# A change to a kernel

A Trainium2 kernel in raw Bass. Each change is traced through the code before it is run; then its result is given, and at the end why.

## The inputs

From the reference program:

~~~python
kernel_name = 'mk_conv_preact_d2_conv_nchw64_r2_66e8d2'
~~~

The reference program's inputs, by name, type and shape:

~~~text
x: float32 [16, 32, 64, 64]
L0_conv_w: float32 [32, 32, 3, 3]
L0_conv_b: float32 [32]
L0_conv_w_child: float32 [32, 32, 3, 3]
L0_conv_b_child: float32 [32]
L0_conv_gate: float32 [1]
L1_conv_dictionary: float32 [512, 256]
~~~

## The kernel

This version passes the check below. Parts that the changes do not touch are left out, as marked.

~~~python
import numpy as np
# ... lines 2 to 7 stand in the diff
ALU = mybir.AluOpType
ACT = mybir.ActivationFunctionType
AX = mybir.AxisListType
def build_program(nc, x_in, w_in, b_in, wc_in, bc_in, gate_in, dict_in, out):
    IMAGES, C, H, W = x_in.shape
    P = 128
    ATOM_DIM, ATOMS = dict_in.shape
    PATCH = 4
    GR = H // PATCH
    PIX = GR * W
    PAD_W = W + 2
    STEPS = 5
    SLOTS = 2
    PAIR = 2
    GROUPS = IMAGES // PAIR
    RING = SLOTS * PAIR
    KEPT = 12
    TILES = 4
    CHUNKS = ATOMS // P
    TAPS = 9
    HALF = PIX // 2
    PATCHES = PIX // PATCH
# ... lines 30 to 33 left out
    NORM_EPS = 1e-10
    JUNK = 3
# ... lines 36 to 45 stand in the diff
        def sb(name, shape, dt=F32):
            return ctx.enter_context(nc.sbuf_tensor(name, shape, dt))
        def sem(name):
            return ctx.enter_context(nc.semaphore(name))
        gram_dram = nc.dram_tensor("gram", [ATOMS, ATOMS], F32, kind="Internal").ap()
        coef_dram = nc.dram_tensor("coef", [IMAGES * PLACES, 1], F32, kind="Internal").ap()
        ident = sb("ident", [P, P])
        same_channel = sb("same_channel", [P, P])
        center = sb("center", [P, P])
        ones = sb("ones", [P, P])
# ... lines 56 to 66 left out
        d_t = sb("d_t", [P, CHUNKS, PATCH, P])
# ... lines 68 to 72 left out
        gn = sb("gn", [P, 12, SLOTS * 2 * PAIR])
        x1 = sb("x1", [P, KEPT, PATCH, PATCHES])
# ... lines 75 to 105 left out
        coef_t = [sb(f"coef_t{m}", [P, CHUNKS, PATCHES]) for m in range(RING)]
# ... lines 107 to 110 left out
        d_tmp = x1[:, KEPT - 1, :, :]
        d_norm = x1[:, KEPT - 2, :, :]
        gram = coef_t[0][:, :, :]
        zeros = sb("zeros", [P, CHUNKS * PATCHES])[:, :]
# ... lines 115 to 119 left out
        conv_ps = ctx.enter_context(nc.psum_tensor("conv_ps", [P, 2, HALF], F32))
        back_ps = [ctx.enter_context(nc.psum_tensor(f"back_ps{b}", [P, 2, PATCHES], F32)) for b in range(2)]
# ... lines 122 to 128 stand in the diff
        w_loaded = sem("w_loaded")
        d_loaded = sem("d_loaded")
        pads_zero = sem("pads_zero")
        w_sum_ready = sem("w_sum_ready")
        w_sum_ps = sem("w_sum_ps")
# ... lines 134 to 139 stand in the diff
        d_ready = sem("d_ready")
        d_t_ps = sem("d_t_ps")
        d_t_done = sem("d_t_done")
        gram_ps = sem("gram_ps")
        gram_sb_done = sem("gram_sb_done")
        gram_stored = sem("gram_stored")
        xa_loaded = [sem(f"xa_loaded{m}") for m in range(RING)]
        xb_loaded = [sem(f"xb_loaded{m}") for m in range(RING)]
# ... lines 148 to 150 left out
        sums_done = sem("sums_done")
        var_ready = sem("var_ready")
        root_done = sem("root_done")
# ... lines 154 to 159 left out
        x1_done = sem("x1_done")
# ... lines 161 to 170 left out
        scattered = [sem(f"scattered{m}") for m in range(RING)]
        coef_loaded = [sem(f"coef_loaded{m}") for m in range(RING)]
        tail_row_ready = sem("tail_row_ready")
        tail_row_ps = sem("tail_row_ps")
        tail_coef = sem("tail_coef")
        recon_ps = sem("recon_ps")
        y_done = sem("y_done")
        y_stored = [sem(f"y_stored{b}") for b in range(2)]
        dve_step = sem("dve_step")
# ... lines 180 to 194 stand in the diff
                                                     xa[inner, m, 0:1], xb[inner, m, GR - 1:GR])]
        @block.sync
        def _(sp):
            def rows_of(image, q):
                return image[:, q:H:PATCH, :]
            def channels(q):
                return slice(q * C, (q + 1) * C)
            def load_a(n):
                for q in range(PATCH):
                    down = q // (PATCH - 1)
                    sp.dma_start(xa[channels(q), n % RING, down:GR + down, 1:W + 1], rows_of(x_in[n], q)
                                 ).then_inc(xa_loaded[n % RING], 16)
            def load_b(n):
                for q in range(PATCH):
                    up = q // (PATCH - 1)
                    sp.dma_start(xb[channels(q), n % RING, 0:GR - up, 1:W + 1], rows_of(x_in[n], q + 1)
                                 ).then_inc(xb_loaded[n % RING], 16)
            def load_after(n):
                if n < IMAGES:
                    sp.wait_ge(conv_done, 2 * (n - RING) + 2)
                    load_a(n)
                    load_b(n)
            def for_all_groups(t):
                return t.rearrange("(a o) n -> a o n", a=1).to_broadcast([PATCH, C, t.shape[1]])
            def store_zeros(g):
                if g < LAST:
                    places = coef_dram[2 * g * PLACES:2 * (g + 1) * PLACES, :]
                    sp.dma_start(places.rearrange("(i p n) a -> p i (n a)", i=PAIR, p=P),
# ... lines 223 to 228 stand in the diff
                places = coef_dram[n * PLACES:(n + 1) * PLACES, :]
# ... lines 230 to 235 stand in the diff
                                 ).then_inc(y_stored[n % 2], 16)
            sp.dma_start(gate[:, 0:1], gate_in.rearrange("(a b) -> a b", a=1).to_broadcast([P, 1])).then_inc(gate_loaded, 16)
            for i, (w_d, b_d) in enumerate([(w_in, b_in), (wc_in, bc_in)]):
# ... lines 239 to 246 left out
            d_view = dict_in.rearrange("(c r x) a -> r c (x a)", r=PATCH, x=PATCH)
            for q in range(PATCH):
# ... lines 249 to 252 left out
            load_after(4)
            load_after(5)
# ... lines 255 to 285 stand in the diff
        @block.gpsimd
        def _(pool):
            n = 0
            def step(ins):
                nonlocal n
                n += 1
                ins.then_inc(pool_step, 1)
                pool.wait_ge(pool_step, n)
            step(nc.gpsimd.memset(ident[:, :], 0.0))
# ... lines 295 to 312 left out
            pool.sem_inc(const_done, 1)
            def gather(g, k):
                s, r = g % 2, g // 2
                pool.wait_ge(idx_ready[s], (STEPS - 1) * r + k + 1)
                for t in range(TILES):
                    pool.indirect_dma_start(out=rows[s][:, k, t, :], out_offset=None, in_=gram_dram[:, :],
# ... lines 319 to 324 stand in the diff
                for i in range(first, last):
                    t, j = divmod(i, STEPS)
                    pool.indirect_dma_start(out=coef_dram[:, :],
# ... lines 328 to 345 stand in the diff
                return nc.tensor.matmul(dst, lhs, rhs, start=start, stop=stop, skip_group_check=skip)
# ... lines 347 to 352 stand in the diff
                    col = columns(yg, 1)
                    mm(dst[:, :, col], same_channel[:, :], sum_1[:, yg % 2, 0:2, :], True, False, True)
                    last = mm(dst[:, 0, col], same_channel[:, :], sum_1[:, yg % 2, 2, :], False, True, True)
                    first = False
                if xg is not None:
                    pe.wait_ge(x_stats, 2 * PAIR * (xg + 1))
                    last = mm(dst[:, :, columns(xg, 0)], same_channel[:, :], sum_x[:, xg % 2, :, :], first, True, True)
                last.then_inc(sums_ps, 1)
                sums_asked += 1
            def transpose_atoms():
                pe.wait_ge(d_ready, 1)
                for k in range(CHUNKS):
                    for c in range(PATCH):
                        last = nc.tensor.transpose(back_ps[k][:, c // 2, c % 2 * P:(c % 2 + 1) * P],
                                                   d_sb[:, c, k * P:(k + 1) * P], ident[:, :])
                last.then_inc(d_t_ps, 1)
            def gram_matrix():
                for k in range(CHUNKS):
                    for c in range(PATCH):
# ... lines 372 to 377 stand in the diff
                pe.wait_ge(w_mid_ready, n // PAIR + 1)
                for b in range(2):
                    if n > 0:
                        pe.wait_ge(x1_done, 2 * n - 1 + b)
                    if b == 1:
                        pe.wait_ge(sums_done, sums_asked)
                    for i, kx in enumerate((0, 2, 1)):
                        wk = w_mid[:, m, :] if kx == 1 else w_taps[:, kx, :]
                        rows_ = slice(b * GR // 2, (b + 1) * GR // 2)
                        for half, src in enumerate((xa[:, m], xb[:, m])):
                            part = slice(half * P // 2, (half + 1) * P // 2)
# ... lines 389 to 400 stand in the diff
                    for c in range(PATCH):
                        last = mm(h[s][:, t, :], zt[:, c, :], d_sb[:, c, :], t % 2 == 0 and c == 0, c == PATCH - 1, True)
                    if t % 2:
                        last.then_inc(h_ready[s], 1)
            def update(g, k):
                s, r = g % 2, g // 2
                for t in range(TILES):
                    pe.wait_ge(rows_in[s][t], 16 * ((STEPS - 1) * r + k + 1))
                    pe.wait_ge(diag_ready[s], TILES * ((STEPS - 1) * r + k) + t + 1)
                    for j in range(k + 1):
                        last = mm(h[s][:, t, :], diag[s][:, t, j, :], rows[s][:, j, t, :], False, j == k, True)
                    if t % 2:
                        last.then_inc(h_ready[s], 1)
            def tail_transposes(m):
                for t in range(2):
                    pe.wait_ge(tail_row_ready, 2 * m + t + 1)
                    for k in range(CHUNKS):
# ... lines 418 to 493 stand in the diff
            nc.scalar.activation(gate[:, 1:2], gate[:, 0:1], ACT.Sigmoid).then_inc(gate_done, 1)
# ... lines 495 to 500 stand in the diff
                    use = 2 * n + i
                    if use >= 3:
                        act.wait_ge(x_stats, use - 2)
                    nc.scalar.activation(unread[:, use % 3], xa[:, m, :, 1:W + 1], func,
                                         accum_out=sum_x[:, m // PAIR, i, m % PAIR:m % PAIR + 1]).then_inc(x_stats, 1)
            sums_taken = 0
# ... lines 507 to 525 stand in the diff
                act.wait_ge(xb_loaded[m], 16 * PATCH * (n // RING + 1))
                bias, scale = gn[:, 9, col:col + 1], gn[:, 8, col:col + 1]
                for part in image_parts(m)[every - 1::every]:
                    n_part = part.shape[0]
# ... lines 530 to 535 stand in the diff
                    act.wait_ge(recon_ps, 2 * (n - KEPT) + 2)
                for b in range(2):
                    act.wait_ge(conv_done, 2 * n + 1 + b)
                    nc.scalar.activation(x1[:, n % KEPT, :, b * P:(b + 1) * P].rearrange("p c n -> p n c"),
                                         conv_ps[:, b, :].rearrange("p (n c) -> p n c", c=PATCH), ACT.Identity,
# ... lines 541 to 556 stand in the diff
                    if b == 0 and r + k > 0:
                        act.wait_ge(h_read[s], STEPS * r + k)
                    nc.scalar.activation(score[s][:, 2 * b:2 * b + 2, :], h[s][:, 2 * b:2 * b + 2, :], ACT.Abs
                                         ).then_inc(score_ready[s], 1)
            def diags(g, k):
                s, r = g % 2, g // 2
                act.wait_ge(dx_ready[s], (STEPS - 1) * r + k + 1)
                if r + k > 0:
                    act.wait_ge(h_ready[s], 2 * (STEPS * r + k) + 2)
                for t in range(TILES):
# ... lines 567 to 579 stand in the diff
                                     ).then_inc(tail_coef, 1)
            act.sem_inc(y_done, 2)
            act.wait_ge(pads_zero, 1)
# ... lines 583 to 606 stand in the diff
                last = nc.scalar.activation(d_t[:, k, :, :].rearrange("p c n -> p (c n)"),
# ... lines 608 to 693 stand in the diff
            n = 0
            def step(ins):
                nonlocal n
                n += 1
                ins.then_inc(dve_step, 1)
                return n
# ... lines 700 to 713 left out
            dve.sem_inc(pads_zero, 1)
# ... lines 715 to 724 left out
            def together(*parts):
                parts = list(parts)
                while parts:
                    for part in list(parts):
                        if next(part, parts) is parts:
# ... lines 730 to 732 left out
            def run(*parts):
                for _ in together(*parts):
                    pass
            vars_made = 0
# ... lines 737 to 745 stand in the diff
                c = step(v.tensor_tensor(gn[:, 3, col], gn[:, 2, col], gn[:, 3, col], ALU.subtract))
                yield
                after(c)
# ... lines 749 to 757 stand in the diff
                c = step(v.tensor_tensor(gn[:, 6, col], gn[:, 6, col], gn[:, 4, col], ALU.mult))
                yield
                after(c)
                c = step(v.tensor_tensor(gn[:, 7, col], gn[:, 5, col], gn[:, 6, col], ALU.add))
                yield
                after(c)
                c = step(v.tensor_scalar(gn[:, 7, col], gn[:, 7, col], 0.5, None, ALU.mult))
# ... lines 765 to 776 left out
                if yg is not None:
                    dve.sem_inc(y_params, 1)
                if xg is not None:
                    dve.sem_inc(x_params, 1)
# ... lines 781 to 786 left out
                    dve.sem_inc(w_mid_ready, 1)
            picked_g = [0, 0]
            picked_h = [0, 0]
            def all_picked(s):
                after(picked_h[s])
                dve.sem_inc(h_read[s], 1)
            def scan(g, k, other=iter(()), read=None):
                s, r = g % 2, g // 2
                first = []
# ... lines 796 to 809 left out
            def select(g, k):
# ... lines 811 to 837 left out
                if k < STEPS - 1:
                    dve.sem_inc(idx_ready[s], 1)
                elif g == LAST:
                    step(v.tensor_copy(idx_last[:, :], idx_u[s][:, k, :]))
                else:
# ... lines 843 to 845 left out
                    first = first_place[s][:, :].rearrange("p (t a) -> p t a", a=1).to_broadcast([P, TILES, STEPS])
# ... lines 847 to 888 left out
            def solve(g, k):
# ... lines 890 to 929 left out
                if k < STEPS - 1:
                    dve.sem_inc(dx_ready[s], 1)
# ... lines 932 to 935 left out
                else:
# ... lines 937 to 939 left out
                    dve.sem_inc(x_last_ready[s], 1)
# ... lines 941 to 943 left out
            dve.sem_inc(w_sum_ready, 1)
# ... lines 945 to 974 left out
            dve.sem_inc(w_ready, 1)
            dve.wait_ge(const_done, 1)
            run(variance(None, 0))
            for m in range(1, RING):
                half = first_place[m // 2][:, 2 * (m % 2):2 * (m % 2) + 2]
                step(v.tensor_scalar(half, half, float(m * PLACES), None, ALU.add))
            run(norm_params(None, 0))
            def apply_norm_x(m):
                dve.wait_ge(xb_loaded[m], 16 * PATCH)
# ... lines 984 to 988 left out
                dve.sem_inc(x_normed_dve, 1)
            apply_norm_x(0)
            apply_norm_x(1)
            dve.wait_ge(d_sq_ps, 1)
            step(v.tensor_copy(d_norm[:, 0, :], back_ps[0][:, 0, :]))
            sync()
            dve.sem_inc(d_nrm, 1)
# ... lines 996 to 1006 left out
            for c in range(PATCH):
                step(v.tensor_tensor(d_sb[:, c, :], d_sb[:, c, :], d_norm[:, 2, :], ALU.mult))
            sync()
            dve.sem_inc(d_ready, 1)
            dve.wait_ge(x1_done, 4)
            c = step(v.scalar_tensor_tensor(out=z[:, 1, :, :], in0=x1[:, 1, :, :], scalar=1.0, in1=x1[:, 1, :, :],
# ... lines 1013 to 1027 stand in the diff
            sync()
            for k in range(CHUNKS):
                step(v.scalar_tensor_tensor(out=gram[:, k, k * P:(k + 1) * P], in0=ident[:, :], scalar=DIAG_EPS,
                                            in1=gram[:, k, k * P:(k + 1) * P], op0=ALU.mult, op1=ALU.add))
            sync()
            dve.sem_inc(gram_sb_done, 1)
            nothing = iter(())
            pending, read = nothing, None
# ... lines 1036 to 1064 stand in the diff
                                                 None, ALU.is_equal))
            sync()
            x_tail = x_neg[LAST % 2]
            for m in range(PAIR):
# ... lines 1069 to 1079 left out
                for t in (2 * m, 2 * m + 1):
                    after(done[t])
                    dve.sem_inc(tail_row_ready, 1)
# ... lines 1083 to 1098 left out
~~~

## The check

Each version is built for the chip and then run in the instruction-level simulator with its race detector on. The run must end, and the outputs must be finite and agree with the reference within bounds. A version can fail by a data race, a semaphore race, a deadlock, NaN or inf, wrong values, a read of memory that it has not written, or a refusal by the build. The simulator fills memory that was never written with NaN and refuses most reads of bytes that still belong to an earlier tile.

## Change 1, to the kernel above

~~~diff
--- before.py
+++ after.py
@@ -2,6 +2,7 @@
 import concourse.bass as bass
 import concourse.mybir as mybir
 from contextlib import ExitStack
+from itertools import chain
 F32 = mybir.dt.float32
 BF16 = mybir.dt.bfloat16
 U32 = mybir.dt.uint32
@@ -36,10 +37,10 @@
     MASKED = 3
     even = [(g, k) for g in range(0, GROUPS, 2) for k in range(STEPS)]
     odd = [(g, k) for g in range(1, GROUPS, 2) for k in range(STEPS)]
-    ORDER = even[0:2]
-    for i in range(len(odd) - 2):
-        ORDER += [even[i + 2], odd[i]]
-    ORDER += odd[len(odd) - 2:]
+    ORDER = even[0:1]
+    for i in range(len(odd) - 1):
+        ORDER += [even[i + 1], odd[i]]
+    ORDER += odd[len(odd) - 1:]
     LAST = GROUPS - 1
     ctx = ExitStack()
     with ctx:
@@ -122,7 +123,7 @@
         def sums_view(bank):
             return bank.rearrange("p (i c) -> p i c", i=2)
         sums_conv = sums_view(conv_ps[:, 1, 0:16])
-        sums_h = [sums_view(h[s][:, TILES - 1, 0:16]) for s in range(2)]
+        sums_h = sums_view(h[0][:, TILES - 1, 0:16])
         tail_ps = [conv_ps[:, b, :].rearrange("p (k n) -> p k n", k=CHUNKS) for b in range(2)]
         const_done = sem("const_done")
         gate_loaded = sem("gate_loaded")
@@ -134,6 +135,7 @@
         gate_done = sem("gate_done")
         w_ready = sem("w_ready")
         d_sq = sem("d_sq")
+        d_added = sem("d_added")
         d_sq_ps = sem("d_sq_ps")
         d_nrm = sem("d_nrm")
         d_root = sem("d_root")
@@ -180,15 +182,16 @@
         pool_step = sem("pool_step")
         block = ctx.enter_context(nc.Block())
         def columns(g, which):
-            first = 2 * PAIR * (g % 2) + PAIR * which
+            first = 2 * PAIR * ((g + which) % 2) + PAIR * which
             return slice(first, first + PAIR)
         def sums_of(yg, xg):
             if yg is None:
-                return [columns(xg, 0)]
+                return columns(xg, 0)
             if xg is None:
-                return [columns(yg, 1)]
-            first = 2 * PAIR * (yg % 2)
-            return [slice(first, first + 2 * PAIR)]
+                return columns(yg, 1)
+            return slice(columns(xg, 0).start, columns(yg, 1).stop)
+        def group(g):
+            return g if 0 <= g < GROUPS else None
         def image_parts(m):
             inner = slice(0, (PATCH - 1) * C)
             return [part[:, :, 1:W + 1] for part in (xa[:, m, 1:GR], xb[:, m, 0:GR - 1],
@@ -223,6 +226,8 @@
                                  zeros.rearrange("p (a n) -> p a n", a=1).to_broadcast([P, PAIR, CHUNKS * PATCHES])
                                  ).then_inc(zeros_stored[g % 2], 16)
             def load_coef(n):
+                if n < 0:
+                    return
                 sp.wait_ge(scattered[n % RING], 16 * 2 * STEPS * (n // RING + 1))
                 if n >= RING:
                     sp.wait_ge(recon_ps, 2 * (n - RING) + 2)
@@ -230,6 +235,8 @@
                 sp.dma_start(coef_t[n % RING][:, :, :], places.rearrange("(k p n) a -> p k (n a)", k=CHUNKS, p=P)
                              ).then_inc(coef_loaded[n % RING], 16)
             def store(n):
+                if n < 0:
+                    return
                 sp.wait_ge(y_done, 2 * n + 4)
                 for q in range(PATCH):
                     sp.dma_start(rows_of(out[n], q), y[channels(q), n % 2, :].rearrange("p (g w) -> p g w", w=W)
@@ -255,31 +262,40 @@
             sp.wait_ge(gram_sb_done, 1)
             sp.dma_start(gram_dram.rearrange("(k p) a -> p k a", p=P), gram[:, :, :]).then_inc(gram_stored, 16)
             sp.wait_ge(pads_zero, 1)
+            load_after(6)
             store_zeros(0)
-            load_after(6)
+            load_after(7)
             store_zeros(1)
-            load_after(7)
             for g, k in ORDER:
-                front, back = g + 2, g - 3
-                if k == 0:
-                    load_after(2 * front + RING)
-                    if back >= 0:
-                        store(2 * back)
-                    store_zeros(g + 2)
-                elif k == 1:
-                    load_after(2 * front + 1 + RING)
-                    if back >= 0:
-                        store(2 * back + 1)
-                    if g >= 2:
+                if g % 2 == 0:
+                    if k == 0:
+                        store(2 * (g - 3))
+                        load_after(2 * (g + 4))
+                    elif k == 1:
                         load_coef(2 * (g - 2))
-                elif k == 2 and g == LAST:
-                    store(2 * (g - 2))
-                    store(2 * (g - 2) + 1)
-                elif k == 3 and g == LAST:
-                    load_coef(2 * (g - 1))
-                elif k == 4 and g >= 1:
-                    load_coef(2 * (g - 1) + 1)
-            for n in range(IMAGES - 4, IMAGES):
+                    elif k == 3:
+                        load_after(2 * (g + 5))
+                        load_coef(2 * (g - 2) + 1)
+                    elif k == 4:
+                        load_after(2 * (g + 5) + 1)
+                        store(2 * (g - 2) + 1)
+                        load_coef(2 * (g - 1))
+                        store_zeros(g + 2)
+                else:
+                    if k == 0:
+                        load_after(2 * (g + 3) + 1)
+                    elif k == 1:
+                        store(2 * (g - 4) + 1)
+                        store_zeros(g + 2)
+                    elif k == 2:
+                        store(2 * (g - 3))
+                    elif k == 3:
+                        load_coef(2 * (g - 2) + 1)
+            store(2 * (LAST - 2))
+            load_coef(2 * (LAST - 1))
+            store(2 * (LAST - 2) + 1)
+            load_coef(2 * (LAST - 1) + 1)
+            for n in range(2 * (LAST - 1), IMAGES):
                 store(n)
             for b in range(2):
                 sp.wait_ge(y_stored[b], 16 * PATCH * IMAGES // 2)
@@ -319,6 +335,8 @@
                                             in_offset=bass.IndirectOffsetOnAxis(ap=idx_u[s][:, k, t:t + 1], axis=0)
                                             ).then_inc(rows_in[s][t], 16)
             def scatter(g, first, last):
+                if g < 0:
+                    return
                 s, r = g % 2, g // 2
                 pool.wait_ge(x_last_ready[s], r + 1)
                 pool.wait_ge(zeros_stored[s], 16 * (r + 1))
@@ -328,18 +346,35 @@
                                             out_offset=bass.IndirectOffsetOnAxis(ap=place[s][:, t, j:j + 1], axis=0),
                                             in_=x_last[s][:, t, j:j + 1], in_offset=None
                                             ).then_inc(scattered[2 * s + t // 2], 16)
+            pool.wait_ge(d_sq, 1)
+            for c in range(1, PATCH):
+                step(nc.gpsimd.tensor_tensor(d_tmp[:, 0, :], d_tmp[:, 0, :], d_tmp[:, c, :], ALU.add))
+            pool.sem_inc(d_added, 1)
             pool.wait_ge(gram_stored, 16)
             for g, k in ORDER:
                 if k < STEPS - 1:
                     gather(g, k)
-                if k == 1 and g >= 2:
-                    scatter(g - 2, 8, 11)
-                elif k == 2 and g >= 1:
-                    scatter(g - 1, 0, 4)
-                elif k == 3 and g >= 1:
-                    scatter(g - 1, 4, 8 if g < LAST else TILES * STEPS)
-                elif k == 4 and 1 <= g < LAST:
-                    scatter(g - 1, 11, TILES * STEPS)
+                if g % 2 == 0:
+                    if k == 0:
+                        scatter(g - 2, 0, 7)
+                    elif k == 2:
+                        scatter(g - 2, 17, 19)
+                    elif k == 3:
+                        scatter(g - 1, 5, 9)
+                    elif k == 4:
+                        scatter(g - 1, 15, TILES * STEPS)
+                else:
+                    if k == 0:
+                        scatter(g - 3, 13, 17)
+                    elif k == 1:
+                        scatter(g - 3, 19, TILES * STEPS)
+                        scatter(g - 2, 0, 5)
+                    elif k == 2:
+                        scatter(g - 2, 9, 15)
+                    elif k == 3 and g == LAST:
+                        scatter(g - 1, 0, TILES * STEPS)
+                    elif k == 4 and g < LAST:
+                        scatter(g - 1, 7, 13)
         @block.tensor
         def _(pe):
             def mm(dst, lhs, rhs, start, stop, skip=False):
@@ -347,6 +382,8 @@
             sums_asked = 0
             def sums(yg, xg, dst=sums_conv):
                 nonlocal sums_asked
+                if yg is None and xg is None:
+                    return
                 first = True
                 if yg is not None:
                     pe.wait_ge(y_stats, PAIR * (yg + 1))
@@ -372,6 +409,8 @@
                         last = mm(h[1][:, 2 * k, :], d_sb[:, c, k * P:(k + 1) * P], d_sb[:, c, :], c == 0, c == PATCH - 1)
                 last.then_inc(gram_ps, 1)
             def conv(n):
+                if n >= IMAGES:
+                    return
                 m = n % RING
                 pe.wait_ge(x_normed, n + 1)
                 pe.wait_ge(x_normed_dve, min(n + 1, PAIR))
@@ -389,12 +428,14 @@
                             last = mm(conv_ps[part, b, :], wk[:, part], src[:, rows_, kx:kx + W], i == 0, i == 2, True)
                     last.then_inc(conv_done, 1)
             def correlate(g):
+                if g >= GROUPS:
+                    return
                 s, r = g % 2, g // 2
                 pe.wait_ge(z_done, PAIR * (g + 1))
                 if r > 0:
                     pe.wait_ge(h_read[s], STEPS * r)
                 else:
-                    pe.wait_ge(sums_done, 2 if s == 0 else 4)
+                    pe.wait_ge(sums_done, 3)
                     pe.wait_ge(gram_sb_done, s)
                 for t in range(TILES):
                     zt = z[:, PAIR * s + t // 2, :, t % 2 * P:(t % 2 + 1) * P]
@@ -418,76 +459,84 @@
                         last = nc.tensor.transpose(tail_ps[m][:, k, t * P:(t + 1) * P],
                                                    tail_row[:, 2 * m + t, k * P:(k + 1) * P], ident[:, :])
                 last.then_inc(tail_row_ps, 1)
-            def reconstruct(n):
-                for q, half in enumerate((1, 0)):
-                    pe.wait_ge(y_done, 2 * n + q + 1)
-                    for c2 in range(2):
-                        mm(back_ps[half][:, c2, :], ident[:, :], x1[:, n % KEPT, 2 * half + c2, :], c2 == 0, False, True)
-                    if q == 0:
-                        if n < PAIR * LAST:
-                            pe.wait_ge(coef_loaded[n % RING], 16 * (n // RING + 1))
-                        else:
-                            pe.wait_ge(tail_coef, n - PAIR * LAST + 1)
-                    for c2 in range(2):
-                        for k in range(CHUNKS):
-                            last = mm(back_ps[half][:, c2, :], d_t[:, k, 2 * half + c2, :], coef_t[n % RING][:, k, :], False,
-                                      k == CHUNKS - 1, True)
-                    last.then_inc(recon_ps, 1)
+            def reconstruct(n, q):
+                if n < 0:
+                    return
+                half = 1 - q
+                pe.wait_ge(y_done, 2 * n + q + 1)
+                for c2 in range(2):
+                    mm(back_ps[half][:, c2, :], ident[:, :], x1[:, n % KEPT, 2 * half + c2, :], c2 == 0, False, True)
+                if n < PAIR * LAST:
+                    pe.wait_ge(coef_loaded[n % RING], 16 * (n // RING + 1))
+                else:
+                    pe.wait_ge(tail_coef, n - PAIR * LAST + 1)
+                for c2 in range(2):
+                    for k in range(CHUNKS):
+                        last = mm(back_ps[half][:, c2, :], d_t[:, k, 2 * half + c2, :], coef_t[n % RING][:, k, :], False,
+                                  k == CHUNKS - 1, True)
+                last.then_inc(recon_ps, 1)
             pe.wait_ge(const_done, 1)
             pe.wait_ge(w_sum_ready, 1)
             mm(conv_ps[:, 0, 0:2], ones[:, :], w_sum[:, :], True, True).then_inc(w_sum_ps, 1)
             sums(None, 0)
-            pe.wait_ge(d_sq, 1)
-            for c in range(PATCH):
-                last = mm(back_ps[0][:, 0, :], ones[:, :], d_tmp[:, c, :], c == 0, c == PATCH - 1)
-            last.then_inc(d_sq_ps, 1)
             pe.wait_ge(w_ready, 1)
             conv(0)
+            pe.wait_ge(d_added, 1)
+            mm(back_ps[0][:, 0, :], ones[:, :], d_tmp[:, 0, :], True, True).then_inc(d_sq_ps, 1)
             conv(1)
-            sums(None, 1, sums_h[0])
             transpose_atoms()
+            gram_matrix()
             sums(0, None)
-            gram_matrix()
+            sums(None, 1, sums_h)
             correlate(0)
             conv(2)
-            pe.wait_ge(gram_sb_done, 1)
-            sums(None, 2, sums_h[1])
             conv(3)
             pe.wait_ge(d_t_done, 1)
             for g, k in ORDER:
-                front, back = g + 2, g - 3
                 if k < STEPS - 1:
                     update(g, k)
-                if k == 0:
-                    if g == 0:
-                        sums(1, None)
-                    elif g < LAST:
-                        sums(g + 1, g + 3 if g + 3 < GROUPS else None)
-                    if front < GROUPS:
-                        conv(2 * front)
-                    if back >= 0:
-                        reconstruct(2 * back)
-                elif k == 1:
-                    if front < GROUPS:
-                        conv(2 * front + 1)
-                    if back >= 0:
-                        reconstruct(2 * back + 1)
-                    if g == 0:
-                        correlate(1)
-                        pe.wait_ge(x1_done, 2 * (2 * front + 1) + 2)
-                        sums(None, 3)
-                elif k == 2 and g == LAST:
-                    reconstruct(2 * (g - 2))
-                    reconstruct(2 * (g - 2) + 1)
-                elif k == 3 and g == LAST:
-                    reconstruct(2 * (g - 1))
-                    reconstruct(2 * (g - 1) + 1)
-                elif k == 4 and front < GROUPS:
-                    correlate(front)
+                if g % 2 == 0:
+                    if k == 0:
+                        reconstruct(2 * (g - 3), 0)
+                        reconstruct(2 * (g - 3), 1)
+                        if g == 0:
+                            sums(1, 2)
+                        conv(2 * (g + 2))
+                        if g == 0:
+                            correlate(1)
+                            pe.wait_ge(x1_done, 2 * (2 * (g + 2)) + 2)
+                            sums(None, 3)
+                    elif k == 3:
+                        reconstruct(2 * (g - 2), 0)
+                    elif k == 4:
+                        correlate(g + 2)
+                        sums(group(g + 3), group(g + 4))
+                        reconstruct(2 * (g - 2) + 1, 0)
+                        reconstruct(2 * (g - 2) + 1, 1)
+                else:
+                    if k == 0:
+                        reconstruct(2 * (g - 4) + 1, 0)
+                        conv(2 * (g + 1) + 1)
+                    elif k == 1:
+                        reconstruct(2 * (g - 4) + 1, 1)
+                        sums(group(g + 1), None)
+                        conv(2 * (g + 2))
+                    elif k == 2:
+                        reconstruct(2 * (g - 3), 1)
+                        conv(2 * (g + 2) + 1)
+                    elif k == 4:
+                        correlate(g + 2)
+                        if g + 4 < GROUPS:
+                            pe.wait_ge(x1_done, 2 * (2 * (g + 3)) + 2)
+                            sums(None, g + 4)
+            for n in range(PAIR * (LAST - 2), PAIR * LAST):
+                for q in range(2):
+                    reconstruct(n, q)
             for m in range(PAIR):
                 tail_transposes(m)
-            for m in range(PAIR):
-                reconstruct(PAIR * LAST + m)
+            for n in range(PAIR * LAST, IMAGES):
+                for q in range(2):
+                    reconstruct(n, q)
         @block.scalar
         def _(act):
             act.wait_ge(gate_loaded, 16)
@@ -495,6 +544,8 @@
             act.wait_ge(gate_done, 1)
             nc.scalar.activation(gate[:, 2:3], gate[:, 1:2], ACT.Sqrt)
             def x_statistics(n):
+                if n >= IMAGES:
+                    return
                 m = n % RING
                 act.wait_ge(xa_loaded[m], 16 * PATCH * (n // RING + 1))
                 for i, func in enumerate((ACT.Copy, ACT.Square)):
@@ -507,19 +558,23 @@
             roots_taken = 0
             def copy_sums(yg, xg, src=sums_conv):
                 nonlocal sums_taken
+                if yg is None and xg is None:
+                    return
                 sums_taken += 1
                 act.wait_ge(sums_ps, sums_taken)
-                for col in sums_of(yg, xg):
-                    last = nc.scalar.activation(gn[:, 1:3, col], src[:, :, col], ACT.Copy, scale=1.0 / (H * W))
-                last.then_inc(sums_done, 1)
+                col = sums_of(yg, xg)
+                nc.scalar.activation(gn[:, 1:3, col], src[:, :, col], ACT.Copy, scale=1.0 / (H * W)).then_inc(sums_done, 1)
             def root(yg, xg):
                 nonlocal roots_taken
+                if yg is None and xg is None:
+                    return
                 roots_taken += 1
                 act.wait_ge(var_ready, roots_taken)
-                for col in sums_of(yg, xg):
-                    last = nc.scalar.activation(gn[:, 5, col], gn[:, 4, col], ACT.Sqrt)
-                last.then_inc(root_done, 1)
+                col = sums_of(yg, xg)
+                nc.scalar.activation(gn[:, 5, col], gn[:, 4, col], ACT.Sqrt).then_inc(root_done, 1)
             def norm_x(n, every=1):
+                if n >= IMAGES:
+                    return
                 m = n % RING
                 col = columns(n // PAIR, 0).start + n % PAIR
                 act.wait_ge(x_params, n // PAIR + 1)
@@ -530,6 +585,8 @@
                     last = nc.scalar.activation(part, part, ACT.Identity, bias=bias[0:n_part], scale=scale[0:n_part])
                 last.then_inc(x_normed, 1)
             def out_conv(n):
+                if n >= IMAGES:
+                    return
                 s, i = n // PAIR % 2, n % PAIR
                 col = columns(n // PAIR, 0).start + i
                 if n >= KEPT:
@@ -541,16 +598,22 @@
                                          bias=gn[:, 10, col:col + 1], accum_out=sum_1[:, s, 2 * b, i:i + 1]
                                          ).then_inc(x1_done, 1)
             def square_sum(n):
+                if n >= IMAGES:
+                    return
                 s, i = n // PAIR % 2, n % PAIR
                 act.wait_ge(x1_done, 2 * n + 2)
                 nc.scalar.activation(z[:, n % RING, :, :], x1[:, n % KEPT, :, :], ACT.Square,
                                      accum_out=sum_1[:, s, 1, i:i + 1]).then_inc(y_stats, 1)
             def norm_y(n):
+                if n >= IMAGES:
+                    return
                 col = columns(n // PAIR, 1).start + n % PAIR
                 act.wait_ge(y_params, n // PAIR + 1)
                 nc.scalar.activation(z[:, n % RING, :, :], x1[:, n % KEPT, :, :], ACT.Identity,
                                      bias=gn[:, 9, col:col + 1], scale=gn[:, 8, col:col + 1]).then_inc(z_done, 1)
             def scores(g, k):
+                if g >= GROUPS:
+                    return
                 s, r = g % 2, g // 2
                 for b in range(2):
                     act.wait_ge(h_ready[s], 2 * (STEPS * r + k) + b + 1)
@@ -567,13 +630,15 @@
                     for j in range(k + 1):
                         last = nc.scalar.activation(diag[s][:, t, j, :], ident[:, :], ACT.Copy, scale=dx[s][:, t, j:j + 1])
                     last.then_inc(diag_ready[s], 1)
-            def out_back(n):
+            def out_back(n, q):
+                if n < 0:
+                    return
+                half = 1 - q
                 dst = y[:, n % 2, :].rearrange("p (n c) -> p c n", c=PATCH)
-                if n >= 2:
+                if n >= 2 and q == 0:
                     act.wait_ge(y_stored[n % 2], 16 * PATCH * (n // 2))
-                for q, half in enumerate((1, 0)):
-                    act.wait_ge(recon_ps, 2 * n + q + 1)
-                    nc.scalar.activation(dst[:, 2 * half:2 * half + 2, :], back_ps[half][:, :, :], ACT.Copy).then_inc(y_done, 1)
+                act.wait_ge(recon_ps, 2 * n + q + 1)
+                nc.scalar.activation(dst[:, 2 * half:2 * half + 2, :], back_ps[half][:, :, :], ACT.Copy).then_inc(y_done, 1)
             def copy_tail(m):
                 act.wait_ge(tail_row_ps, m + 1)
                 nc.scalar.activation(coef_t[PAIR * (LAST % 2) + m][:, :, :], tail_ps[m][:, :, :], ACT.Copy, scale=-1.0
@@ -583,24 +648,25 @@
             x_statistics(0)
             x_statistics(1)
             copy_sums(None, 0)
+            root(None, 0)
             act.wait_ge(d_loaded, 16 * PATCH)
             nc.scalar.activation(d_tmp[:, :, :], d_sb[:, :, :], ACT.Square).then_inc(d_sq, 1)
-            root(None, 0)
             norm_x(0, 2)
             norm_x(1, 2)
+            out_conv(0)
+            square_sum(0)
             act.wait_ge(d_nrm, 1)
             nc.scalar.activation(d_norm[:, 1, :], d_norm[:, 0, :], ACT.Sqrt).then_inc(d_root, 1)
             x_statistics(2)
+            out_conv(1)
             x_statistics(3)
-            out_conv(0)
-            square_sum(0)
-            out_conv(1)
-            copy_sums(None, 1, sums_h[0])
             copy_sums(0, None)
+            copy_sums(None, 1, sums_h)
+            root(0, None)
+            norm_y(1)
             root(None, 1)
-            root(0, None)
             norm_x(2)
-            norm_y(1)
+            scores(0, 0)
             norm_x(3)
             act.wait_ge(d_t_ps, 1)
             for k in range(CHUNKS):
@@ -608,86 +674,100 @@
                                             back_ps[k][:, :, :].rearrange("p a n -> p (a n)"), ACT.Copy)
             last.then_inc(d_t_done, 1)
             x_statistics(4)
-            scores(0, 0)
-            x_statistics(5)
+            diags(0, 0)
             out_conv(2)
             square_sum(2)
-            copy_sums(None, 2, sums_h[1])
-            diags(0, 0)
+            x_statistics(5)
             out_conv(3)
             square_sum(3)
-            root(None, 2)
             scores(0, 1)
+            copy_sums(1, 2)
+            root(1, 2)
             norm_x(4)
-            norm_x(5)
-            copy_sums(1, None)
+            norm_y(2)
+            norm_y(3)
             out_conv(4)
             square_sum(4)
-            root(1, None)
             diags(0, 1)
-            norm_y(2)
-            norm_y(3)
-            scores(0, 2)
-            out_conv(5)
-            square_sum(5)
             x_statistics(6)
             x_statistics(7)
             scores(1, 0)
-            x_statistics(8)
             copy_sums(None, 3)
-            root(None, 3)
+            scores(0, 2)
+            norm_x(5)
             for g, k in ORDER[2:]:
-                front, back = g + 2, g - 3
-                if k == STEPS - 1:
-                    if front < GROUPS:
-                        scores(front, 0)
-                    for n in (2 * (g + 4), 2 * (g + 4) + 1):
-                        if n < IMAGES:
-                            norm_x(n)
-                    if 2 * (g + 5) < IMAGES:
-                        x_statistics(2 * (g + 5))
-                    continue
-                diags(g, k)
-                if k == 0:
-                    if g == 1:
-                        norm_x(6)
-                        norm_x(7)
-                    scores(g, 1)
-                    if g < LAST:
-                        copy_sums(g + 1, g + 3 if g + 3 < GROUPS else None)
-                    if front < GROUPS:
-                        out_conv(2 * front)
-                        square_sum(2 * front)
-                    if back >= 0:
-                        out_back(2 * back)
-                elif k == 1:
-                    if g < LAST:
+                if g % 2 == 0:
+                    if k == 0:
+                        diags(g, 0)
                         norm_y(2 * (g + 1))
                         norm_y(2 * (g + 1) + 1)
-                    scores(g, 2)
-                    if front < GROUPS:
-                        out_conv(2 * front + 1)
-                        square_sum(2 * front + 1)
-                    if back >= 0:
-                        out_back(2 * back + 1)
-                elif k == 2:
-                    scores(g, 3)
-                    if 2 * (g + 4) + 1 < IMAGES:
-                        x_statistics(2 * (g + 4) + 1)
-                    if g == LAST:
-                        out_back(2 * (g - 2))
-                        out_back(2 * (g - 2) + 1)
+                        norm_x(2 * (g + 2))
+                        scores(g, 1)
+                        out_back(2 * (g - 3), 0)
+                        out_back(2 * (g - 3), 1)
+                        out_conv(2 * (g + 2))
+                        square_sum(2 * (g + 2))
+                    elif k == 1:
+                        diags(g, 1)
+                        scores(g, 2)
+                    elif k == 2:
+                        diags(g, 2)
+                        scores(g, 3)
+                        norm_x(2 * (g + 3))
+                    elif k == 3:
+                        root(group(g + 2), None)
+                        diags(g, 3)
+                        scores(g, 4)
+                        out_back(2 * (g - 2), 0)
+                        out_conv(2 * (g + 3))
+                        square_sum(2 * (g + 3))
+                    else:
+                        out_conv(2 * (g + 3) + 1)
+                        square_sum(2 * (g + 3) + 1)
+                        scores(g + 2, 0)
+                        copy_sums(group(g + 3), group(g + 4))
+                        out_back(2 * (g - 2) + 1, 0)
+                        out_back(2 * (g - 2) + 1, 1)
+                        x_statistics(2 * (g + 5))
+                        x_statistics(2 * (g + 5) + 1)
                 else:
-                    if g + 1 < LAST:
-                        root(g + 2, g + 4 if g + 4 < GROUPS else None)
-                    scores(g, 4)
-                    if g == LAST:
-                        out_back(2 * (g - 1))
-                        out_back(2 * (g - 1) + 1)
+                    if k == 0:
+                        root(None, group(g + 2))
+                        diags(g, 0)
+                        x_statistics(2 * (g + 3))
+                        scores(g, 1)
+                        out_back(2 * (g - 4) + 1, 0)
+                    elif k == 1:
+                        diags(g, 1)
+                        out_conv(2 * (g + 1) + 1)
+                        square_sum(2 * (g + 1) + 1)
+                        scores(g, 2)
+                        out_back(2 * (g - 4) + 1, 1)
+                        copy_sums(group(g + 1), None)
+                        norm_x(2 * (g + 2) + 1)
+                    elif k == 2:
+                        diags(g, 2)
+                        norm_y(2 * (g + 1))
+                        norm_y(2 * (g + 1) + 1)
+                        scores(g, 3)
+                        out_back(2 * (g - 3), 1)
+                        x_statistics(2 * (g + 3) + 1)
+                    elif k == 3:
+                        root(group(g + 2), group(g + 3))
+                        diags(g, 3)
+                        scores(g, 4)
+                    else:
+                        scores(g + 2, 0)
+                        copy_sums(None, group(g + 4))
+                        norm_x(2 * (g + 3) + 1)
+            for n in range(PAIR * (LAST - 2), PAIR * LAST):
+                for q in range(2):
+                    out_back(n, q)
             for m in range(PAIR):
                 copy_tail(m)
-            for m in range(PAIR):
-                out_back(PAIR * LAST + m)
+            for n in range(PAIR * LAST, IMAGES):
+                for q in range(2):
+                    out_back(n, q)
         @block.vector
         def _(dve):
             v = nc.vector
@@ -737,9 +817,11 @@
             params_made = 0
             def variance(yg, xg):
                 nonlocal vars_made
+                if yg is None and xg is None:
+                    return
                 vars_made += 1
                 dve.wait_ge(sums_done, vars_made)
-                col, = sums_of(yg, xg)
+                col = sums_of(yg, xg)
                 c = step(v.tensor_tensor(gn[:, 3, col], gn[:, 1, col], gn[:, 1, col], ALU.mult))
                 yield
                 after(c)
@@ -749,9 +831,11 @@
                 v.tensor_scalar(gn[:, 4, col], gn[:, 3, col], 0.0, GN_EPS, ALU.max, ALU.add).then_inc(var_ready, 1)
             def norm_params(yg, xg):
                 nonlocal params_made
+                if yg is None and xg is None:
+                    return
                 params_made += 1
                 dve.wait_ge(root_done, params_made)
-                col, = sums_of(yg, xg)
+                col = sums_of(yg, xg)
                 c = step(v.reciprocal(gn[:, 6, col], gn[:, 5, col]))
                 yield
                 after(c)
@@ -1013,15 +1097,15 @@
                                             op0=ALU.mult, op1=ALU.mult, accum_out=sum_1[:, 0, 1, 1:2]))
             after(c)
             dve.sem_inc(y_stats, 1)
-            run(variance(None, 1))
             run(variance(0, None))
-            run(norm_params(None, 1))
             run(norm_params(0, None))
             col = columns(0, 1).start
             c = step(v.tensor_scalar(z[:, 0, :, :], x1[:, 0, :, :], gn[:, 8, col:col + 1], gn[:, 9, col:col + 1],
                                      ALU.mult, ALU.add))
             after(c)
             dve.sem_inc(z_done, 1)
+            run(variance(None, 1))
+            run(norm_params(None, 1))
             dve.wait_ge(gram_ps, 1)
             for k in range(CHUNKS):
                 step(v.tensor_copy(gram[:, k, :], h[1][:, 2 * k, :]))
@@ -1036,29 +1120,30 @@
             for g, k in ORDER:
                 in_scan = in_extract = nothing
                 if (g, k) == (0, 1):
-                    in_extract = variance(1, None)
-                elif (g, k) == (0, 2):
-                    in_extract = variance(None, 3)
-                elif (g, k) == (1, 0):
-                    in_scan = norm_params(None, 3)
-                elif k == 1 and 1 <= g < LAST:
-                    in_scan = variance(g + 1, g + 3 if g + 3 < GROUPS else None)
-                    in_extract = norm_params(g + 1, g + 3 if g + 3 < GROUPS else None)
+                    in_scan = chain(variance(1, 2), norm_params(1, 2))
+                elif g % 2 == 0:
+                    if k == 0 and g > 0:
+                        in_scan = variance(group(g + 1), group(g + 2))
+                    elif k == 2:
+                        in_extract = norm_params(None, group(g + 3))
+                else:
+                    if k == 0:
+                        in_scan = variance(None, group(g + 2))
+                    elif k == 2:
+                        in_scan = variance(group(g + 1), None)
+                        in_extract = norm_params(group(g + 1), None)
+                    elif k == 4:
+                        in_scan = norm_params(group(g + 2), group(g + 3))
                 scan(g, k, together(pending, in_scan), read)
                 select(g, k)
-                chain = solve(g, k)
-                extract(g, k, chain, in_extract)
-                pending, read = chain, g % 2
-                if (g, k) in ((0, 0), (0, 1)) or g == LAST and k >= 2:
+                solving = solve(g, k)
+                extract(g, k, solving, in_extract)
+                pending, read = solving, g % 2
+                if (g, k) == (0, 0) or g == LAST and k >= STEPS - 2:
                     all_picked(read)
                     run(pending)
                     pending, read = nothing, None
-                if (g, k) == (0, 0):
-                    run(variance(None, 2))
-                    run(norm_params(None, 2))
-                elif (g, k) == (0, 1):
-                    run(norm_params(1, None))
-                elif (g, k) == (LAST, STEPS - 2):
+                if (g, k) == (LAST, STEPS - 2):
                     for j in range(STEPS - 1):
                         for t in range(TILES):
                             step(v.tensor_scalar(tail_mask[:, j, t, :], iota_short[:, :], idx_u[LAST % 2][:, j, t:t + 1],
~~~

### Trace

1. Hunks in order.
- Import of `chain`; `ORDER` becomes (0,0),(0,1),(1,0),(0,2),(1,1),(0,3),(1,2),(0,4),(1,3),(2,0),(1,4),(2,1),(3,0)…
- `sums_h` is only `h[0][:, 3, 0:16]`; new semaphore `d_added`.
- `columns`, `sums_of`, `group`: new `gn` column mapping.
- SP: guards; loads, `store`, `load_coef`, `store_zeros` rescheduled.
- Pool: three adds into `d_tmp[:, 0, :]`; `scatter` ranges re-cut.
- PE: guards; `correlate` waits `sums_done` 3; `reconstruct(n, q)` split; one `d_tmp` matmul; new schedule.
- ACT: guards; `out_back(n, q)` split; new prologue and loop.
- DVE: `variance`/`norm_params` rescheduled; the flush `all_picked(read); run(pending)` is dropped for (0,1).

2. Columns. `columns(g,0)` starts at 4·(g%2), `columns(g,1)` at 4·((g+1)%2)+2. Joint calls are (1,2), (3,4), (5,6): x columns 0:2, y columns 2:4, and `sums_of` gives 0:4. The slice covers both.

3. Statistics order. PE `sums`, ACT `copy_sums`, DVE `variance`, ACT `root` and DVE `norm_params` each run (–,0),(0,–),(–,1),(1,2),(–,3),(2,–),(3,4),(–,5),(4,–),(5,6),(–,7),(6,–),(7,–). The counters `sums_taken`, `vars_made`, `roots_taken`, `params_made` therefore name the same items.

4. Pool adds. All operands are SBUF views of `x1`, legal for GpSimd. `pool.wait_ge(d_sq, 1)` follows the ACT Square; each `step` waits on `pool_step`; `pe.wait_ge(d_added, 1)` precedes the matmul. The ones-matmul of the summed squares equals the old four-matmul sum.

5. PSUM sums. Is `h[0]` overwritten before the copy? `sums(None, 1, sums_h)` is the third copy and `correlate(0)` has `pe.wait_ge(sums_done, 3)`. The removed `pe.wait_ge(gram_sb_done, 1)` guarded `sums_h[1]`, now gone; `correlate(1)` keeps `pe.wait_ge(gram_sb_done, s)`. `sums(None, 3)` follows `x1_done` 10 (image 4 read out), `sums(None, 5)` follows `x1_done` 18 (image 8). `sums(2, None)` waits `y_stats` 6 from `square_sum(5)`, which waits `x1_done` 12. Bank 1 of `conv_ps` is guarded each time.

6. Scatter coverage. Group 0: 0–7 at (2,0), 7–13 at (1,4), 13–17 at (3,0), 17–19 at (2,2), 19–20 at (3,1). Group 1: 0–5, 5–9, 9–15, 15–20 at (3,1),(2,3),(3,2),(2,4). Group LAST−1: 0–20 at (LAST,3). Ten DMAs per `scattered` semaphore match `16 * 2 * STEPS` = 160. The reuse waits for `place` and `x_last` are in lines left out.

7. Reconstruction. Image 0 at (2,3) and (3,2), image 1 at (2,4), image 2 at (4,0), image 3 at (5,0) and (5,1); ACT `out_back` has the same positions. `y_done` starts at 2, so `2 * n + q + 1` is the previous copy out of the same bank. The loop ends at image 2(LAST−3)+1 and the tail starts at 2(LAST−2). Stores run 0,1,2,3 at (3,2),(2,4),(4,0),(5,1). `out_conv(12)` at (4,0) needs `recon_ps` 2, given at (3,2). Nothing is skipped.

8. Front end. `norm_x` runs 6,7,8,9 at (0,2),(1,1),(2,0),(1,4); `conv` 5,6,7,8 at (1,0),(1,1),(1,2),(2,0); `x_statistics` 8,9,10,11 at (1,0),(1,2),(0,4),(0,4). Each sequence ascends, so the counted waits hold. `load_after(8)` needs `conv_done` 10 from `conv(4)` at PE (0,0), reachable.

9. The dropped flush. After `extract(0, 1, solving, …)` the generator `solve(0,1)` stays in `pending`; the test is now `(g, k) == (0, 0) or g == LAST and k >= STEPS - 2`. Its remainder, with `dve.sem_inc(dx_ready[s], 1)` near the end of `solve`, is driven only by `scan(1, 0, together(pending, in_scan), read)`. For (1,0), `in_scan = variance(None, group(g + 2))`, that is (–,3).

10. What `together` emits at (1,0). Round one advances `pending` by one `next`, then `variance`, whose first line on the queue is `dve.wait_ge(sums_done, vars_made)` with `vars_made` = 5. Everything of `pending` beyond that one `next` lies behind that wait on the DVE queue.

11. Who gives `sums_done` 5? ACT `copy_sums(None, 3)`. The ACT prologue ends `diags(0, 1)`, `x_statistics(6)`, `x_statistics(7)`, `scores(1, 0)`, `copy_sums(None, 3)`. The Trainium skill, PSUM — Partial Sum Buffer, states that the ScalarE and VectorE queues are strict FIFO. `diags(0, 1)` opens with `act.wait_ge(dx_ready[s], (STEPS - 1) * r + k + 1)`, value 2: `solve(0,0)` gives 1, `solve(0,1)` must give 2.

12. Is there a cycle? ACT waits `dx_ready[0]` 2. DVE reaches that increment only after `sums_done` 5. The fifth copy stands behind `diags(0, 1)`, and itself needs PE `sums(None, 3)`, which waits `x_stats` 16 from `x_statistics(7)`, also behind `diags(0, 1)`. `scores(1, 0)`, the only producer of `score_ready[1]` for the first scan of slot 1, is behind it too. No other engine increments `dx_ready` or `sums_done` in the printed lines.

13. What could open it? Only an increment of `dx_ready` emitted inside `extract(0,1)`. The bodies of `scan`, `solve` and `extract` are left out. The printed lines keep `run(pending)` after `all_picked(read)` wherever the next trip belongs to the same group, which has a purpose only if `extract` leaves the solve unfinished; the increment sits about 40 lines into `solve`, at its end.

14. Do later trips share the pattern? At (3,0) `variance(None,5)` needs the copy at ACT (1,4), and `scores(3,0)` is there as well; both precede `diags(2,1)`. At (2,0) `variance(3,4)` needs the copy at ACT (0,4), before `diags(1,3)`; `root(3,4)` ahead of that `diags` is fed in the same scan. At (1,2) `variance(2,–)` needs the copy at (1,1), before `diags(0,3)`. The steady loop puts producers first; the prologue alone places `diags(0, 1)` ahead of them.

15. Before the cycle. `conv(0)`, `d_added`, `d_sq_ps`, `d_nrm`, `d_root`, `d_ready`, `y_stats` 2, `z_done` 2, `scores(0,0)`, the flush of (0,0), `update(0,0)` after `conv(3)`, `scores(0,1)`, `copy_sums(1,2)` and `root(1,2)` each have a producer earlier on its own queue. The run reaches `diags(0, 1)` without a race found.

16. Weighing. Steps 2 to 8 close on printed lines, apart from the reuse waits of step 6. The cycle of steps 9 to 12 depends on program order only, so it would be met on every schedule, early, before any scatter or store. Its one open point is how far `extract` advances `solve`. The forecast is a hang with ACT on `dx_ready[0]` ≥ 2 and DVE at (1,0) on a semaphore that only later ACT instructions raise.

Verdict before the run: it deadlocks (chance of passing: 24 in 100).

### Result

The version deadlocked.

~~~text
DeadlockException: Deadlock detected!
simulate(): machine quiescent with 10 timeline(s) still parked — deadlock:
  Core 0: DVE waits for ACT, ACT waits for DVE.
  Core 0: DVE is stuck at I-3999 (Max, kernel.py:883): score_ready1 (Sem145) is 0 and must be >= 1. ACT I-2795 (Activation, kernel.py:622) would add 1, but comes 15 instructions after I-2775, where ACT is stuck; 39 more instructions would add to it.
  Core 0: ACT is stuck at I-2775 (EventSemaphore, just before kernel.py:631): dx_ready0 (Sem156) is 1 and must be >= 2. DVE I-4030 (EventSemaphore, just before kernel.py:1019) would add 1, but comes 17 instructions after I-3999, where DVE is stuck; 14 more instructions would add to it.
  Core 0: PL is stuck at I-433 (RegisterMove, just before kernel.py:334): idx_ready1 (Sem147) is 0 and must be >= 1. DVE I-4040 (EventSemaphore, just before kernel.py:942) would add 1, but comes 23 instructions after I-3999, where DVE is stuck; 15 more instructions would add to it.
  Core 0: PE is stuck at I-1475 (Matmult, kernel.py:381): x_stats (Sem128) is 12 and must be >= 16. ACT I-2786 (Activation, kernel.py:555) would add 1, but comes 10 instructions after I-2775, where ACT is stuck; 19 more instructions would add to it.
  Core 0: SP is stuck at I-144 (DMACopy, kernel.py:208): conv_done (Sem139) is 10 and must be >= 12. PE I-1513 (Matmult, kernel.py:381) would add 1, but comes 28 instructions after I-1475, where PE is stuck; 21 more instructions would add to it.
~~~

## Trying a fix

Steps 9 to 12 found this cycle. DVE parks at `score_ready1` 0 of 1 in `scan(1, 0)`; ACT parks at `dx_ready0` 1 of 2 in `diags(0, 1)`. Moving that call behind `scores(1, 0)` and `copy_sums(None, 3)` supplies both scan inputs and keeps the dropped flush.

~~~diff
--- before.py
+++ after.py
@@ -689,9 +689,9 @@
             out_conv(4)
             square_sum(4)
-            diags(0, 1)
             x_statistics(6)
             x_statistics(7)
             scores(1, 0)
             copy_sums(None, 3)
+            diags(0, 1)
             scores(0, 2)
             norm_x(5)
~~~

`correlate(1)` and `sums(None, 3)` sit at PE (0,0), ahead of `update(0, 1)`, so the moved calls need nothing from `diags(0, 1)`. DVE then gets `score_ready1` and `sums_done` 5 and can raise `dx_ready0` to 2. `scores(0, 2)` stays behind `diags(0, 1)`, its source. Counted sequences keep their order. The risk is a later race or deadlock in the new loop, tied to left-out waits, that this early stop hid. Chance of passing: 77 in 100.

The patched version passed the check.

The run confirms that the moved `diags(0, 1)` ends the circular wait and that no later fault follows in the simulator; the patched version was not run on a chip. It cures the fault and leaves the flush at (0,1) dropped. Given up is the early place of the diagonals: they now stand behind both statistics, `scores(1, 0)` and `copy_sums(None, 3)`. No run tested whether passing `scores(1, 0)` alone suffices. The DVE flush test is another place to mend.

## Why change 1 failed

The rule comes from the code and from the Trainium skill, PSUM — Partial Sum Buffer: the ScalarE and VectorE queues are strict FIFO, so a wait blocks everything behind it. In the passing kernel `diags(0, 1)` also preceded `scores(1, 0)`, but the flush at (0,1) finished the solve before any later scan. The cycle rests on queue order alone, so a chip would hang too (not run).

The trace in hindsight. Steps 9, 11, 12 and 13 decided it: the dropped flush, the wait of `diags(0, 1)`, `scores(1, 0)` behind it, and the inference that `extract` leaves the solve unfinished. Steps 10 and 12 led with `sums_done` 5 as the blocking wait; the message shows DVE stopped at the Max on `score_ready1`, the edge that step 12 named second. Whether the `sums_done` wait also stands ahead of the increment of `dx_ready0` is not shown, since the body of `scan` is left out; the patched version feeds both. Step 11 ends its list of the ACT prologue too early: `scores(0, 2)` and `norm_x(5)` follow `copy_sums(None, 3)`, which does not alter the cycle. Step 13's doubt is settled: `dx_ready0` had only its first increment, and the second lies behind the Max of that scan. The patched version leaves the lines of steps 2 to 8 and the loop lines of step 14 unchanged and passes in the simulator.

To carry over. Where a change reorders a software pipeline and drops a flush of a deferred generator, find where its semaphore increment is now emitted, and check that every wait ahead of it can be met, directly or through further engines, without any instruction that stands behind the consumer waiting for that increment. Check the hand-written prologue apart from the steady loop.
